# A change to a kernel

A Trainium2 kernel in Tile for eight cores. Each change is traced through the code before it is run; then its result is given, and at the end why.

## The inputs

From the reference program:

~~~python
kernel_name = 'mk_xattn_ffn_d1_seqx_r8_0e5efb'
~~~

The reference program's inputs, by name, type and shape, before any split over the cores:

~~~text
x: bfloat16 [16, 128, 256]
ctx_2048: bfloat16 [16, 128, 256]
mask_Bx1x2048_fk1: bfloat16 [16, 1, 256]
L0_xattn_Wq: bfloat16 [128, 128]
L0_xattn_bq: bfloat16 [128]
L0_xattn_Wk: bfloat16 [128, 128]
L0_xattn_bk: bfloat16 [128]
L0_xattn_Wv: bfloat16 [128, 128]
L0_xattn_bv: bfloat16 [128]
L0_ffn_w_norm: bfloat16 [256]
L0_ffn_w_gv: bfloat16 [2048, 256]
L0_ffn_w_out: bfloat16 [256, 1024]
~~~

## The kernel

This version passes the check below. Lines that stand in the diff are not repeated here, as marked.

~~~python
import math
import concourse.bass as bass
import concourse.tile as tile
from concourse import mybir
from concourse.libnrt import PhysicalAddress
from concourse.replica_groups import get_dma_mask_from_physical
from concourse.masks import make_identity
BF = mybir.dt.bfloat16
F16 = mybir.dt.float16
F32 = mybir.dt.float32
ALU = mybir.AluOpType
ACTF = mybir.ActivationFunctionType
AX = mybir.AxisListType
CORES = ("core_a", "core_b", "hbm")
ALL = [list(range(8))]
EPS = 1e-5
MAGIC = 1536.0
NOK = 68 * 128 - 0.5
ISQ = 1.0 / math.sqrt(8.0)
def input_shard_spec():
    return {
        "x": (CORES, None, None),
        "ctx_2048": (CORES, None, None),
        "mask_Bx1x2048_fk1": (CORES, None, None),
        "L0_ffn_w_gv": (CORES, None),
        "L0_ffn_w_out": (None, CORES),
    }
def kernel(tc, ins, outs):
    nc = tc.nc
    out = outs[0]
    et = mybir.EngineType
    order = {et.PE, et.DVE, et.Activation, et.Pool, et.SP}
    with (
        tc.manual_schedule(engines=order),
        tc.sbuf_pool(name="const", bufs=1) as cp,
# ... lines 36 to 42 stand in the diff
        wq = cp.tile([128, 128], BF, name="wq")
        wk = cp.tile([128, 128], BF, name="wk")
# ... lines 45 to 58 stand in the diff
        nc.scalar.dma_start(out=c_sb[:, 0, :], in_=c_in[:, 0, :])
        nc.sync.dma_start(out=wgv[:], in_=ins["L0_ffn_w_gv"][:, :].rearrange("(k p) d -> p k d", p=128))
        nc.sync.dma_start(out=wo[:], in_=ins["L0_ffn_w_out"][:, :].rearrange("(k p) h -> p k h", p=128))
        nc.sync.dma_start(out=wv[:], in_=ins["L0_xattn_Wv"][:, :])
        nc.sync.dma_start(out=c_sb[:, 1, :], in_=c_in[:, 1, :])
# ... lines 64 to 71 stand in the diff
        nc.gpsimd.dma_start(out=bk[:], in_=ins["L0_xattn_bk"][:].rearrange("(p o) -> p o", o=1))
        pw = cp.tile([128, 4], F32, name="pw")
        nc.vector.memset(pw[:], -0.5)
        nc.vector.memset(pw[:, 1:2], 0.5)
        ones = cp.tile([128, 128], F32, name="ones")
        nc.vector.memset(ones[:], 2.0 ** -19)
        magic = cp.tile([128, 1], F32, name="magic")
        nc.vector.memset(magic[:], MAGIC)
# ... lines 80 to 86 stand in the diff
        ones_bf = cp.tile([128, 128], BF, name="ones_bf")
        nc.gpsimd.memset(ones_bf[:], 1.0)
        ident16 = cp.tile([128, 128], F16, name="ident16")
        nc.vector.tensor_copy(ident16[:], ident[:])
        mjf = cp.tile([128, 4], F32, name="mjf")
        nc.vector.reduce_sum(mjf[:], ident[:].rearrange("p (g j d) -> p j g d", g=4, j=4), axis=AX.XY)
        nc.vector.memset(kg[:, 0], 0.0)
        st = cp.tile([128, 2, 6], F32, name="st")
        mv = cp.tile([128, 2, 2], F32, name="mv")
        vps = cp.tile([128, 2], F32, name="vps")
        rst = cp.tile([128, 2], F32, name="rst")
        xn = cp.tile([128, 2, 256], F16, name="xn")
# ... lines 99 to 106 stand in the diff
            else:
                eng.tensor_copy(wt[:], pt[:])
        kf = cp.tile([128, 256], F16, name="kf")
        qm = cp.tile([128, 2, 4, 256], F16, name="qm")
        q_sb = cp.tile([128, 256], F16, name="q_sb")
        v_sb = cp.tile([128, 4, 16, 9], F16, name="v_sb")
        bq32 = cp.tile([128, 1], F32, name="bq32")
        bqj = cp.tile([128, 4], F32, name="bqj")
        bk32 = cp.tile([128, 1], F32, name="bk32")
        ms32 = cp.tile([128, 4], F32, name="ms32")
        dm = cp.tile([128, 4, 128], F16, name="dm")
        wall = cp.tile([128, 8, 512], BF, name="wall")
        wall2 = cp.tile([128, 8, 256], BF, name="wall2")
        mw = cp.tile([128, 2], F32, name="mw")
        mwe = cp.tile([128, 1], F32, name="mwe")
        wnf = cp.tile([128, 256], F32, name="wnf")
        wraw = cp.tile([128, 768], BF, name="wraw")
# ... lines 124 to 135 stand in the diff
            with tc.collective(replica_groups=ALL, shared_outs=[dst], sems=1) as cc:
                (recv,) = cc.sems
# ... lines 138 to 144 stand in the diff
        def vprep_ev(pv):
            nc.vector.tensor_tensor(
                v_sb[:, :, :, 0:8], pv[:].rearrange("p i (h d) -> p i h d", h=16),
                ms32[:].unsqueeze(2).unsqueeze(3).broadcast_to([128, 4, 16, 8]), ALU.mult)
            nc.vector.tensor_copy(v_sb[:, :, :, 8], ms32[:].unsqueeze(2).broadcast_to([128, 4, 16]))
        def w_flip():
            pw6 = pm.tile([128, 6, 128], BF, name="pw6", tag="mm")
            for d in range(2):
                for k in range(2):
                    nc.tensor.transpose(pw6[:, 2 * d + k, :], wgv[:, k, d * 128 : d * 128 + 128], ident[:])
            for k in range(2):
                nc.tensor.transpose(pw6[:, 4 + k, :], wo[:, k, :], ident[:])
            nc.vector.tensor_copy(wraw[:], pw6[:].rearrange("p a b -> p (a b)"))
        thr = cp.tile([128, 2], F32, name="thr")
        nthr = cp.tile([128, 2], F32, name="nthr")
        wneg = cp.tile([128, 768], BF, name="wneg")
        wqt = cp.tile([128, 768], BF, name="wqt")
        def w_mean():
            pws = pm.tile([128, 16], F32, name="pws", tag="mm")
            nc.tensor.matmul(pws[:], ones[:], wsall[:].rearrange("p r f -> p (r f)"), start=True, stop=True)
            tot = cp.tile([128, 2], F32, name="tot")
            nc.vector.reduce_sum(tot[:], pws[:].rearrange("p (r f) -> p f r", f=2), axis=AX.X)
            nc.vector.tensor_scalar(tot[:, 1:2], tot[:, 1:2], 2.0, None, ALU.mult)
            nc.vector.tensor_scalar(nthr[:], tot[:], EPS, -0.5, ALU.max, ALU.mult)
            nc.vector.tensor_scalar(thr[:], tot[:], EPS, 0.5, ALU.max, ALU.mult)
            nc.vector.tensor_scalar(mw[:], tot[:], EPS, None, ALU.max)
            nc.vector.tensor_scalar(mwe[:], tot[:, 0:1], EPS, EPS, ALU.max, ALU.mult)
        def w_quant(i):
            lo, hi = ((0, 512), (512, 768))[i]
            nc.vector.tensor_scalar(wneg[:, lo:hi], wraw[:, lo:hi], nthr[:, i : i + 1], -1.0, ALU.is_lt, ALU.mult)
            nc.vector.scalar_tensor_tensor(wqt[:, lo:hi], wraw[:, lo:hi], thr[:, i : i + 1], wneg[:, lo:hi], ALU.is_gt, ALU.add)
            gather((wall, wall2)[i][:], wqt[:, lo:hi])
        okc = cp.tile([128, 68], BF, name="okc")
        okn = cp.tile([1, 2], F32, name="okn")
        okj = cp.tile([1, 68], F32, name="okj")
        flag = cp.tile([1, 1], mybir.dt.int32, name="flag")
        def check_den(b):
            r = rdens[b][:].rearrange("p t h -> p (t h)")
            c = okc[:, 32 * b : 32 * b + 32]
            lo = wp.tile([128, 32], BF, name="lo")
            nc.gpsimd.tensor_scalar(lo[:], r, 1e-35, None, ALU.is_ge)
            nc.gpsimd.tensor_scalar(c, r, 1e25, None, ALU.is_le)
            nc.gpsimd.tensor_tensor(c, c, lo[:], ALU.mult)
        def check_mask():
            one = cp.tile([128, 4], BF, name="one")
            nc.gpsimd.tensor_scalar(one[:], ms32[:], 1.0, None, ALU.is_equal)
# ... lines 191 to 197 stand in the diff
            nc.gpsimd.tensor_scalar(flag[:], okn[:, 0:1], NOK, None, ALU.is_lt)
        rdens = {}
        o_all = [cp.tile([128, 8, 256], BF, name=f"o_all{b}") for b in range(2)]
        x1s = {}
        pos = {}
# ... lines 203 to 209 stand in the diff
                    h = 4 * (2 * gp + gi) + 2 * jp + ji
                    for t in range(2):
                        for k in range(2):
                            nc.tensor.matmul(
# ... lines 214 to 220 stand in the diff
        def finish_attn(b):
            po = pos[b]
            rden = wp.tile([128, 2, 16], F32, name="rden")
            nc.vector.reciprocal(rden[:], po[:, :, :, 8])
            rdens[b] = rden
            at = wp.tile([128, 2, 128], F16, name="at")
            nc.vector.tensor_tensor(
                at[:].rearrange("p t (h d) -> p t h d", h=16), po[:, :, :, 0:8],
                rden[:].unsqueeze(3).broadcast_to([128, 2, 16, 8]), ALU.mult)
            ats[b] = at
        def x1_mm(b):
            for t in range(2):
# ... lines 233 to 242 stand in the diff
                self.mv2 = self.t([128, 2], "mv2")
                nc.vector.bn_stats(st2[:], px[:])
                nc.vector.bn_aggr(self.mv2[:], st2[:])
                z = self.t([128, 2], "z")
# ... lines 247 to 271 stand in the diff
                    nc.tensor.transpose(self.pqt[:, d, :], self.q16[:, d, :], ident16[:])
            def qflip(self):
                self.qT = self.t([128, 2, 128], "qT", BF)
                nc.vector.tensor_scalar(self.qT[:], self.pqt[:], MAGIC, None, ALU.subtract)
            def scales(self):
                rfs = self.t([128, 1], "rfs")
# ... lines 278 to 285 stand in the diff
                nc.vector.tensor_scalar(r1[:], self.rs[:], 1.0, None, ALU.add)
                nm = self.t([128, 1], "nm")
                nc.vector.scalar_tensor_tensor(nm[:], self.mv2[:, 0:1], -1.0, self.rs[:], ALU.mult, ALU.mult)
                self.base = self.t([128, 256], "base")
                if eng is nc.scalar:
# ... lines 291 to 351 stand in the diff
            for gi in range(2):
                nc.tensor.matmul(
                    ps[:, gi], kg[:, b, 2 * gp + gi, k * 128 : k * 128 + 128],
                    qm[:, b, 2 * jp : 2 * jp + 2, :], start=True, stop=True)
            e = ep.tile([128, 2, 2, 256], BF, name="e", tag="e")
            nc.scalar.activation(e[:], ps[:], ACTF.Exp, scale=ISQ)
            es[b, jp, gp, k] = e
        def ln_stats(b):
            nc.vector.bn_stats(st[:, b, :], x_sb[:, b, :])
            nc.vector.bn_aggr(mv[:, b, :], st[:, b, :])
            nc.vector.tensor_scalar(vps[:, b : b + 1], mv[:, b, 1:2], EPS, None, ALU.add)
            nc.gpsimd.tensor_tensor(rst[:, b : b + 1], vps[:, b : b + 1], pw[:, 0:1], ALU.pow)
        ln_stats(0)
        nc.vector.tensor_copy(bk32[:], bk[:])
        nc.vector.tensor_copy(bq32[:], bq[:])
        nc.gpsimd.tensor_tensor(bqj[:], mjf[:], bq32[:].broadcast_to([128, 4]), ALU.mult)
        warm(20)
        flip(wq, wqT, nc.scalar)
        warm(1)
# ... lines 371 to 379 stand in the diff
                eng.activation(kg[r, 0, g, :], pk2[r, :], ACTF.Identity, bias=bk32[r, :], scale=1.0)
            else:
                eng.tensor_scalar(kg[r, 0, g, :], pk[r, :], bk32[r, :], None, ALU.add)
        k_group(0, nc.scalar)
        k_group(1, nc.vector)
        nc.vector.tensor_scalar(qm[:, 0, 0, :], pq[:], bq32[:], mjf[:, 0:1], ALU.add, ALU.mult)
        nc.scalar.activation(qm[:, 0, 1, :], pq2[:], ACTF.Identity, bias=bqj[:, 1:2], scale=mjf[:, 1:2])
        nc.scalar.activation(
            junk[:], wgv[:].rearrange("p a b -> p (a b)"), ACTF.Abs, accum_out=wsum[:, 0:1])
# ... lines 389 to 395 stand in the diff
        unit(0, 0, 0, 1)
        pv = vprep_mm()
        nc.gpsimd.memset(kg[:, 1], 0.0)
        ln_stats(1)
        for j in (2, 3):
            nc.vector.tensor_scalar(qm[:, 0, j, :], pq[:], bq32[:], mjf[:, j : j + 1], ALU.add, ALU.mult)
        nc.vector.tensor_copy(ms32[:], ms[:])
# ... lines 403 to 424 stand in the diff
            nc.vector.tensor_scalar(qm[:, 1, j, :], q_sb[:], mjf[:, j : j + 1], None, ALU.mult)
# ... lines 426 to 506 stand in the diff
            nc.vector.tensor_scalar(k32[:], pk[:], bk32[:], None, ALU.add)
            pq = q_mm(b)
            q32 = wp.tile([128, 256], F32, name="q32")
            nc.vector.tensor_scalar(q32[:], pq[:], bq32[:], None, ALU.add)
# ... lines 511 to 521 stand in the diff
                nc.vector.tensor_scalar(m2[:, t, :], pms[:], ms32[:, 2 * b + t : 2 * b + t + 1], None, ALU.mult)
                nc.vector.tensor_scalar(neg[:, t, :], m2[:, t, :], -1.0, 1e6, ALU.add, ALU.mult)
            at = wp.tile([128, 2, 128], F16, name="at")
            for h in range(16):
                qh = wp.tile([128, 256], F32, name="qh")
                nc.vector.tensor_scalar(qh[:], q32[:], hind[:, h : h + 1], None, ALU.mult)
                for t in range(2):
                    pd = pm.tile([128, 256], F32, name="pd", tag="mm")
                    nc.tensor.matmul(pd[:], qh[:, t * 128 : t * 128 + 128], k32[:], start=True, stop=True)
                    d = wp.tile([128, 256], F32, name="d")
                    nc.vector.scalar_tensor_tensor(d[:], pd[:], ISQ, m2[:, t, :], ALU.mult, ALU.mult)
                    nc.vector.tensor_tensor(d[:], d[:], neg[:, t, :], ALU.add)
                    nmax = wp.tile([128, 1], F32, name="nmax")
                    nc.vector.tensor_reduce(nmax[:], d[:], axis=AX.X, op=ALU.max)
                    nc.vector.tensor_scalar(nmax[:], nmax[:], -1.0, None, ALU.mult)
                    ex = wp.tile([128, 256], F32, name="ex")
                    den = wp.tile([128, 1], F32, name="den")
                    nc.scalar.activation(ex[:], d[:], ACTF.Exp, bias=nmax[:], accum_out=den[:])
                    nc.vector.tensor_tensor(ex[:], ex[:], m2[:, t, :], ALU.mult)
                    nc.vector.reciprocal(den[:], den[:])
                    pe = pm.tile([128, 2, 128], F32, name="pe", tag="mm")
                    for k in range(2):
                        nc.tensor.transpose(pe[:, k, :], ex[:, k * 128 : k * 128 + 128], ident32[:])
                    eT = wp.tile([128, 2, 128], F32, name="eT")
                    nc.vector.tensor_copy(eT[:], pe[:])
                    pa = pm.tile([128, 8], F32, name="pa", tag="mm")
# ... lines 548 to 558 stand in the diff
            ident32 = cp.tile([128, 128], F32, name="ident32")
# ... lines 560 to 583 stand in the diff
                chip = [PhysicalAddress.from_phys(me - me % 8 + p, node_id=arm.node_id_4) for p in range(8)]
                rank = arm.logical % 8
                (root,) = [pa for pa in chip if pa.to_logical() == arm.logical - rank]
                for b, f in enumerate((f0, f1)):
                    cc.remote_dma(
                        o_all[b][:, rank, :], f.ob[:], remote_sem=cc.sems[b], pid=root.pnc, routing_id=root.rid,
                        dma_engine_mask=get_dma_mask_from_physical(me, root.phys))
                    if rank == 0:
                        n = sum(get_dma_mask_from_physical(pa.phys, me).bit_count() for pa in chip)
                        cc.wait_inc(cc.sems[b], n, acquire=[o_all[b][:]])
                        nc.sync.dma_start(out=out[:, :, :].rearrange("(r b) c t -> b c r t", b=2)[b], in_=o_all[b][:])
~~~

## The check

Each version is built for the chip and then run in the instruction-level simulator with its race detector on. The run must end, and the outputs must be finite and agree with the reference within bounds. A version can fail by a data race, a semaphore race, a deadlock, NaN or inf, wrong values, a read of memory that it has not written, or a refusal by the build. The simulator fills memory that was never written with NaN and refuses most reads of bytes that still belong to an earlier tile. Tile gives a tile its slot at its first write; tiles of one tag take their slots in the order in which the code first writes them, while other ready work may be reordered; a deadlock over slots is found when the kernel is built. The race detector takes semaphore waits and drains, with what follows from them, as order. Queue order serves between TensorE's matmuls and transposes, except in the row-tile case below; on another engine it does not order a compute instruction's write after an earlier compute instruction's read, whatever the distance. It also counts as data races, when nothing orders them, two engines on one PSUM bank and 32-partition quadrant, reads included; two matmuls from different row tiles of one tiling mode into one bank and quadrant; and two Pool instructions in which different Q7 cores both read or both write the same 16 partitions, the cores being counted from each operand's start partition. A wait on an engine's compute instruction covers its earlier compute instructions. Most reads of SBUF or PSUM bytes last written under another tensor's name are refused, padding included.

## Change 1, to the kernel above

~~~diff
--- before.py
+++ after.py
@@ -36,7 +36,8 @@
         tc.sbuf_pool(name="work", bufs=2) as wp,
         tc.sbuf_pool(name="exps", bufs=6) as ep,
         tc.psum_pool(name="pbig", bufs=2) as pb,
-        tc.psum_pool(name="pmm", bufs=4) as pm,
+        tc.psum_pool(name="pmm", bufs=2) as pm,
+        tc.psum_pool(name="pone", bufs=1) as p1,
     ):
         x_sb = cp.tile([128, 2, 256], BF, name="x_sb")
         c_sb = cp.tile([128, 2, 256], BF, name="c_sb")
@@ -45,14 +46,16 @@
         wv = cp.tile([128, 128], BF, name="wv")
         bq = cp.tile([128, 1], BF, name="bq")
         bk = cp.tile([128, 1], BF, name="bk")
-        bv = cp.tile([1, 128], BF, name="bv")
+        bv = cp.tile([128, 128], BF, name="bv")
         ms = cp.tile([128, 4], BF, name="ms")
-        mrow = cp.tile([1, 2, 256], BF, name="mrow")
+        mrow = cp.tile([128, 2, 256], BF, name="mrow")
         wn = cp.tile([128, 256], BF, name="wn")
         wgv = cp.tile([128, 2, 256], BF, name="wgv")
         wo = cp.tile([128, 2, 128], BF, name="wo")
         x_in = ins["x"][:, :, :].rearrange("b c t -> c b t")
         c_in = ins["ctx_2048"][:, :, :].rearrange("b c t -> c b t")
+        nc.vector.memset(bv[:], 0.0)
+        nc.vector.memset(mrow[:], 0.0)
         nc.sync.dma_start(out=x_sb[:, 0, :], in_=x_in[:, 0, :])
         nc.scalar.dma_start(out=wq[:], in_=ins["L0_xattn_Wq"][:, :])
         nc.sync.dma_start(out=wk[:], in_=ins["L0_xattn_Wk"][:, :])
@@ -64,8 +67,8 @@
         nc.sync.dma_start(out=ms[:], in_=ins["mask_Bx1x2048_fk1"][:, 0, :].rearrange("b (k p) -> p (b k)", p=128))
         nc.sync.dma_start(out=x_sb[:, 1, :], in_=x_in[:, 1, :])
         nc.sync.dma_start(out=wn[:], in_=ins["L0_ffn_w_norm"][:].partition_broadcast(128))
-        nc.sync.dma_start(out=bv[:], in_=ins["L0_xattn_bv"][:].rearrange("(o p) -> o p", o=1))
-        nc.sync.dma_start(out=mrow[:], in_=ins["mask_Bx1x2048_fk1"][:, :, :].rearrange("b o t -> o b t"))
+        nc.sync.dma_start(out=bv[0:1, :], in_=ins["L0_xattn_bv"][:].rearrange("(o p) -> o p", o=1))
+        nc.sync.dma_start(out=mrow[0:1], in_=ins["mask_Bx1x2048_fk1"][:, :, :].rearrange("b o t -> o b t"))
         ident = cp.tile([128, 128], BF, name="ident")
         make_identity(nc, ident[:])
         nc.gpsimd.dma_start(out=bq[:], in_=ins["L0_xattn_bq"][:].rearrange("(p o) -> p o", o=1))
@@ -80,7 +83,7 @@
         nmagic = cp.tile([128, 1], F32, name="nmagic")
         nc.vector.memset(nmagic[:], -MAGIC)
         kg = cp.tile([128, 2, 4, 256], F16, name="kg")
-        wu = pb.tile([128, 512], F32, name="wu", tag="big")
+        wu = p1.tile([128, 512], F32, name="wu", tag="po")
         def warm(n):
             for _ in range(n):
                 nc.tensor.matmul(wu[:, 0:128], ident[:], ident[:], start=True, stop=True)
@@ -99,8 +102,8 @@
         wqT = cp.tile([128, 128], BF, name="wqT")
         wkT = cp.tile([128, 128], BF, name="wkT")
         wvT = cp.tile([128, 128], BF, name="wvT")
-        def flip(w, wt, eng):
-            pt = pm.tile([128, 128], BF, name="pt", tag="mm")
+        def flip(w, wt, eng, pool=pm, tag="mm"):
+            pt = pool.tile([128, 128], BF, name="pt", tag=tag)
             nc.tensor.transpose(pt[:], w[:], ident[:])
             if eng is nc.scalar:
                 eng.copy(wt[:], pt[:])
@@ -124,12 +127,12 @@
         wsum = cp.tile([128, 2], F32, name="wsum")
         wsall = cp.tile([128, 8, 2], F32, name="wsall")
         junk = cp.tile([128, 512], BF, name="junk")
-        def k_mm(b):
-            pk = pm.tile([128, 256], F32, name="pk", tag="mm")
+        def k_mm(b, pool=pm, tag="mm"):
+            pk = pool.tile([128, 256], F32, name="pk", tag=tag)
             nc.tensor.matmul(pk[:], wkT[:], c_sb[:, b, :], start=True, stop=True)
             return pk
-        def q_mm(b):
-            pq = pm.tile([128, 256], F32, name="pq", tag="mm")
+        def q_mm(b, pool=pm, tag="mm"):
+            pq = pool.tile([128, 256], F32, name="pq", tag=tag)
             nc.tensor.matmul(pq[:], wqT[:], xn[:, b, :], start=True, stop=True)
             return pq
         def gather(dst, src):
@@ -138,7 +141,7 @@
                 n = cc.remote_dma_broadcast_einops(dst, src, remote_sem=recv, repeat="R p f -> S p R f")
                 cc.wait_inc(recv, n, acquire=[dst])
         def vprep_mm():
-            pv = pm.tile([128, 4, 128], F32, name="pv", tag="mm")
+            pv = p1.tile([128, 4, 128], F32, name="pv", tag="px")
             for i in range(4):
                 nc.tensor.matmul(pv[:, i, :], c_sb[:, i // 2, (i % 2) * 128 : (i % 2) * 128 + 128], wvT[:], start=True, stop=True)
             return pv
@@ -191,7 +194,7 @@
             nc.gpsimd.tensor_scalar(okc[:, 64:68], ms32[:], 0.0, None, ALU.is_equal)
             nc.gpsimd.tensor_tensor(okc[:, 64:68], okc[:, 64:68], one[:], ALU.add)
         def check_mm():
-            pok = pm.tile([128, 68], F32, name="pok", tag="mm")
+            pok = p1.tile([128, 68], F32, name="pok", tag="px")
             nc.tensor.matmul(pok[:], ones_bf[:], okc[:], start=True, stop=True)
             nc.scalar.activation(okj[:], pok[0:1, :], ACTF.Copy, accum_out=okn[:, 0:1])
         def check_flag():
@@ -203,7 +206,7 @@
         es = {}
         def pv_mm(b, jp, gp):
             if b not in pos:
-                pos[b] = pm.tile([128, 2, 16, 9], F32, name="po", tag="mm")
+                pos[b] = p1.tile([128, 2, 16, 9], F32, name="po", tag="po")
             po = pos[b]
             for gi in range(2):
                 for ji in range(2):
@@ -214,7 +217,7 @@
                                 po[:, t, h, :], es[b, jp, gp, k][:, gi, ji, t * 128 : t * 128 + 128],
                                 v_sb[:, 2 * b + k, h, :], start=(k == 0), stop=(k == 1))
         def x_add(b):
-            px = pm.tile([128, 256], F32, name="px", tag="mm")
+            px = p1.tile([128, 256], F32, name="px", tag="px")
             x1s[b] = px
             nc.tensor.matmul(px[:], ident[:], x_sb[:, b, :], start=True, stop=False)
             nc.tensor.matmul(px[:], bv[:], mrow[:, b, :], start=False, stop=False)
@@ -233,10 +236,13 @@
                 nc.tensor.matmul(x1s[b][:, t * 128 : t * 128 + 128], ats[b][:, t, :], dm[:, 2 * b + t, :], start=False, stop=(t == 1))
         ats = {}
         class Ffn:
-            def __init__(self, b, ob=None):
-                self.b, self.p, self.g, self.ob = b, {}, {}, ob
+            def __init__(self, b, tiles=None):
+                self.b, self.p, self.g = b, {}, {}
+                self.tiles = {} if tiles is None else tiles
             def t(self, shape, name, dt=F32):
-                return wp.tile(shape, dt, name=name)
+                if name not in self.tiles:
+                    self.tiles[name] = wp.tile(shape, dt, name=name)
+                return self.tiles[name]
             def stats(self):
                 px = x1s[self.b]
                 st2 = self.t([128, 6], "st2")
@@ -247,25 +253,25 @@
                 nc.vector.tensor_scalar(z[:, 0:1], self.mv2[:, 1:2], 1.0 + EPS, EPS * EPS, ALU.mult, ALU.add)
                 self.si = self.t([128, 1], "si")
                 nc.gpsimd.tensor_tensor(self.si[:], z[:, 0:1], pw[:, 1:2], ALU.pow)
-                nc.vector.tensor_scalar(z[:, 1:2], self.mv2[:, 1:2], EPS, None, ALU.add)
-                self.rs = self.t([128, 1], "rs")
-                nc.gpsimd.tensor_tensor(self.rs[:], z[:, 1:2], pw[:, 0:1], ALU.pow)
                 xw = self.t([128, 256], "xw")
                 nc.vector.scalar_tensor_tensor(xw[:], px[:], self.mv2[:, 0:1], wnf[:], ALU.subtract, ALU.mult)
                 mx = self.t([128, 1], "mx")
                 nc.vector.tensor_reduce(mx[:], xw[:], axis=AX.X, op=ALU.max, apply_absolute_value=True)
+                nc.vector.tensor_scalar(z[:, 1:2], self.mv2[:, 1:2], EPS, None, ALU.add)
+                self.rs = self.t([128, 1], "rs")
+                nc.gpsimd.tensor_tensor(self.rs[:], z[:, 1:2], pw[:, 0:1], ALU.pow)
+                mh = self.t([128, 1], "mh")
+                nc.vector.tensor_scalar(mh[:], mx[:], self.si[:], 1.0 / 127.0, ALU.max, ALU.mult)
                 s = self.t([128, 1], "s")
                 nc.vector.reciprocal(s[:], self.si[:])
-                mh = self.t([128, 1], "mh")
-                nc.vector.tensor_scalar(mh[:], mx[:], self.si[:], 1.0 / 127.0, ALU.max, ALU.mult)
+                ch = self.t([128, 1], "ch")
+                nc.vector.reciprocal(ch[:], mh[:])
                 sw = self.t([128, 1], "sw")
                 nc.vector.tensor_scalar(sw[:], s[:], mwe[:], None, ALU.mult)
-                ch = self.t([128, 1], "ch")
-                nc.vector.reciprocal(ch[:], mh[:])
+                self.q16 = self.t([128, 2, 128], "q16", F16)
+                nc.vector.tensor_scalar(self.q16[:].rearrange("p a b -> p (a b)"), xw[:], ch[:], MAGIC, ALU.mult, ALU.add)
                 self.a = self.t([128, 1], "a")
                 nc.vector.tensor_scalar(self.a[:], mh[:], sw[:], None, ALU.mult)
-                self.q16 = self.t([128, 2, 128], "q16", F16)
-                nc.vector.tensor_scalar(self.q16[:].rearrange("p a b -> p (a b)"), xw[:], ch[:], MAGIC, ALU.mult, ALU.add)
             def qflip_pe(self):
                 self.pqt = pm.tile([128, 2, 128], F16, name="pqt", tag="mm")
                 for d in range(2):
@@ -278,8 +284,9 @@
                 nc.vector.reciprocal(rfs[:], self.a[:])
                 self.hm = self.t([128, 1], "hm")
                 nc.vector.tensor_scalar(self.hm[:], self.a[:], mw[:, 1:2], None, ALU.mult)
-                self.fu = self.t([128, 1], "fu")
-                nc.vector.tensor_scalar(self.fu[:], rfs[:], EPS, None, ALU.mult)
+                self.u = self.t([128, 1025], "u")
+                self.mu2 = self.t([128, 2], "mu2")
+                nc.vector.tensor_scalar(self.u[:, 1024:1025], rfs[:], EPS, None, ALU.mult)
             def base_(self, eng):
                 px = x1s[self.b]
                 r1 = self.t([128, 1], "r1")
@@ -291,61 +298,69 @@
                     nc.scalar.activation(self.base[:], px[:], ACTF.Identity, bias=nm[:], scale=r1[:])
                 else:
                     nc.vector.tensor_scalar(self.base[:], px[:], r1[:], nm[:], ALU.mult, ALU.add)
-            def gv(self, kind, n):
-                pool, tag = ((pm, "mm"), (pb, "big"))[kind if self.b else 1]
-                if self.b or kind == 0:
-                    p = pool.tile([128, 512] if self.b else [128, 2, 512], F32, name="pgv", tag=tag)
-                    self.pair = p
-                p = p[:] if self.b else self.pair[:, kind, :]
-                self.p[kind, n] = p
+            def gv(self, kind, n, pool, tag):
+                p = pool.tile([128, 512], F32, name="pgv", tag=tag)
+                self.p[kind, n] = p[:]
                 r0 = 2 * n + 4 * (1 - kind)
                 for d in range(2):
                     nc.tensor.matmul(
-                        p.rearrange("p (r o) -> p r o", r=2), self.qT[:, d, :],
+                        p[:].rearrange("p (r o) -> p r o", r=2), self.qT[:, d, :],
                         wall[:, r0 : r0 + 2, d * 256 : d * 256 + 256], start=(d == 0), stop=(d == 1))
             def silu(self, n):
                 self.g[n] = self.t([128, 512], f"g{n}")
                 nc.scalar.activation(self.g[n][:], self.p[0, n], ACTF.Silu, scale=self.a[:])
             def gate(self, n):
-                if n == 0:
-                    self.u = self.t([128, 2, 512], "u")
-                    self.mu2 = self.t([128, 2], "mu2")
-                nc.vector.tensor_tensor(self.u[:, n, :], self.g[n][:], self.p[1, n], ALU.mult)
-            def umax(self, n):
-                nc.vector.tensor_reduce(self.mu2[:, n : n + 1], self.u[:, n, :], axis=AX.X, op=ALU.max, apply_absolute_value=True)
+                nc.vector.tensor_tensor(self.u[:, 512 * n : 512 * n + 512], self.g[n][:], self.p[1, n], ALU.mult)
+            def umax(self, n, pool=False):
+                hi = (512, 1025)[n]
+                src = self.u[:, 512 * n : hi]
+                if pool:
+                    w = 256
+                    tr = self.t([128, 256], "tr")
+                    nc.gpsimd.tensor_tensor(tr[:], src[:, 0:256], src[:, 256:512], ALU.abs_max)
+                    while w > 64:
+                        w //= 2
+                        nc.gpsimd.tensor_tensor(tr[:, 0:w], tr[:, 0:w], tr[:, w : 2 * w], ALU.abs_max)
+                    src = tr[:, 0:w]
+                self.usrc = src
+                if not pool:
+                    self.umax_end(n, src)
+            def umax_end(self, n, src=None):
+                src = self.usrc if src is None else src
+                nc.vector.tensor_reduce(self.mu2[:, n : n + 1], src, axis=AX.X, op=ALU.max, apply_absolute_value=True)
             def uscale(self):
-                mu = self.t([128, 1], "mu")
-                nc.vector.tensor_scalar(mu[:], self.mu2[:, 0:1], self.mu2[:, 1:2], self.fu[:], ALU.max, ALU.max)
                 self.muc = self.t([128, 1], "muc")
-                nc.vector.tensor_scalar(self.muc[:], mu[:], 1.0 / 127.0, None, ALU.mult)
+                nc.vector.tensor_scalar(self.muc[:], self.mu2[:, 0:1], self.mu2[:, 1:2], 1.0 / 127.0, ALU.max, ALU.mult)
                 self.cu = self.t([128, 1], "cu")
                 nc.vector.reciprocal(self.cu[:], self.muc[:])
+            def sfin(self):
+                self.sf = self.t([128, 1], "sf")
+                nc.vector.tensor_scalar(self.sf[:], self.muc[:], self.hm[:], None, ALU.mult)
             def uquant(self, n, eng):
-                if n == 0:
-                    self.u16 = self.t([128, 2, 512], "u16", F16)
+                self.u16 = self.t([128, 2, 512], "u16", F16)
+                src = self.u[:, 512 * n : 512 * n + 512]
                 if eng is nc.scalar:
-                    nc.scalar.activation(self.u16[:, n, :], self.u[:, n, :], ACTF.Identity, bias=magic[:], scale=self.cu[:])
+                    nc.scalar.activation(self.u16[:, n, :], src, ACTF.Identity, bias=magic[:], scale=self.cu[:])
                 else:
-                    nc.vector.tensor_scalar(self.u16[:, n, :], self.u[:, n, :], self.cu[:], MAGIC, ALU.mult, ALU.add)
-            def uflip(self, n, eng):
-                if n == 0:
-                    self.uT = self.t([128, 8, 128], "uT", BF)
-                put = pm.tile([128, 4, 128], F16, name="put", tag="mm")
+                    eng.tensor_scalar(self.u16[:, n, :], src, self.cu[:], MAGIC, ALU.mult, ALU.add)
+            def uflip_pe(self, n, pool, tag):
+                self.put = self.put if n else {}
+                put = pool.tile([128, 4, 128], F16, name="put", tag=tag)
                 for i in range(4):
                     nc.tensor.transpose(put[:, i, :], self.u16[:, n, i * 128 : i * 128 + 128], ident16[:])
+                self.put[n] = put
+            def uflip(self, n, eng):
+                self.uT = self.t([128, 8, 128], "uT", BF)
                 if eng is nc.scalar:
-                    nc.scalar.activation(self.uT[:, 4 * n : 4 * n + 4], put[:], ACTF.Identity, bias=nmagic[:], scale=1.0)
+                    nc.scalar.activation(self.uT[:, 4 * n : 4 * n + 4], self.put[n][:], ACTF.Identity, bias=nmagic[:], scale=1.0)
                 else:
-                    nc.vector.tensor_scalar(self.uT[:, 4 * n : 4 * n + 4], put[:], MAGIC, None, ALU.subtract)
-            def final_pe(self):
-                self.sf = self.t([128, 1], "sf")
-                nc.vector.tensor_scalar(self.sf[:], self.muc[:], self.hm[:], None, ALU.mult)
-                self.pf = pm.tile([128, 256], F32, name="pf", tag="mm")
+                    nc.vector.tensor_scalar(self.uT[:, 4 * n : 4 * n + 4], self.put[n][:], MAGIC, None, ALU.subtract)
+            def final_pe(self, pool, tag):
+                self.pf = pool.tile([128, 256], F32, name="pf", tag=tag)
                 for n in range(8):
                     nc.tensor.matmul(self.pf[:], self.uT[:, n, :], wall2[:, n, :], start=(n == 0), stop=(n == 7))
             def final(self):
-                if self.ob is None:
-                    self.ob = self.t([128, 256], "ob", BF)
+                self.ob = self.t([128, 256], "ob", BF)
                 nc.vector.scalar_tensor_tensor(self.ob[:], self.pf[:], self.sf[:], self.base[:], ALU.mult, ALU.add)
         def unit(b, jp, gp, k):
             ps = pb.tile([128, 2, 2, 256], F32, name="ps", tag="big")
@@ -371,9 +386,9 @@
         flip(wk, wkT, nc.scalar)
         warm(3)
         pk = k_mm(0)
-        pk2 = k_mm(0)
+        pk2 = k_mm(0, pb, "big")
         nc.vector.tensor_scalar(xn[:, 0, :], x_sb[:, 0, :], mv[:, 0, 0:1], rst[:, 0:1], ALU.subtract, ALU.mult)
-        pq, pq2 = q_mm(0), q_mm(0)
+        pq2, pq = q_mm(0, pb, "big"), q_mm(0)
         def k_group(g, eng):
             r = slice(32 * g, 32 * g + 32)
             if eng is nc.scalar:
@@ -389,7 +404,7 @@
         nc.vector.tensor_reduce(wsum[:, 1:2], wo[:].rearrange("p a b -> p (a b)"), axis=AX.X, op=ALU.add, apply_absolute_value=True)
         gather(wsall[:], wsum[:])
         warm(5)
-        flip(wv, wvT, nc.vector)
+        flip(wv, wvT, nc.vector, p1, "px")
         k_group(2, nc.vector)
         k_group(3, nc.vector)
         unit(0, 0, 0, 0)
@@ -403,22 +418,23 @@
         vprep_ev(pv)
         unit(0, 0, 1, 0)
         w_flip()
-        pk1 = k_mm(1)
         for i in range(2):
             nc.gpsimd.tensor_scalar(dm[:, i, :], ident16[:], ms32[:, i : i + 1], None, ALU.mult)
         nc.gpsimd.tensor_scalar(wnf[:], wn[:], 1.0 / EPS, None, ALU.mult)
         nc.vector.tensor_scalar(xn[:, 1, :], x_sb[:, 1, :], mv[:, 1, 0:1], rst[:, 1:2], ALU.subtract, ALU.mult)
+        unit(0, 0, 1, 1)
+        pk1 = k_mm(1)
         nc.vector.tensor_scalar(kf[:], pk1[:], bk32[:], None, ALU.add)
         for g in range(4):
             r = slice(32 * g, 32 * g + 32)
             nc.gpsimd.tensor_copy(kg[r, 1, g, :], kf[r, :])
-        unit(0, 0, 1, 1)
+        unit(0, 1, 0, 0)
         pv_mm(0, 0, 0)
-        unit(0, 1, 0, 0)
+        unit(0, 1, 0, 1)
         w_mean()
         w_quant(0)
         pq1 = q_mm(1)
-        unit(0, 1, 0, 1)
+        unit(0, 1, 1, 0)
         pv_mm(0, 0, 1)
         nc.vector.tensor_scalar(q_sb[:], pq1[:], bq32[:], None, ALU.add)
         for j in range(4):
@@ -426,81 +442,82 @@
         w_quant(1)
         for i in range(2, 4):
             nc.gpsimd.tensor_scalar(dm[:, i, :], ident16[:], ms32[:, i : i + 1], None, ALU.mult)
-        unit(0, 1, 1, 0)
+        unit(0, 1, 1, 1)
         x_add(0)
-        unit(0, 1, 1, 1)
+        unit(1, 0, 0, 0)
         pv_mm(0, 1, 0)
-        unit(1, 0, 0, 0)
         unit(1, 0, 0, 1)
         pv_mm(0, 1, 1)
         finish_attn(0)
         unit(1, 0, 1, 0)
+        unit(1, 0, 1, 1)
         x1_mm(0)
         f0, f1 = Ffn(0), Ffn(1)
         f0.stats()
         check_den(0)
         check_mask()
-        unit(1, 0, 1, 1)
+        f0.base_(nc.vector)
+        f0.scales()
         pv_mm(1, 0, 0)
         unit(1, 1, 0, 0)
         unit(1, 1, 0, 1)
         pv_mm(1, 0, 1)
+        unit(1, 1, 1, 0)
         f0.qflip_pe()
         f0.qflip()
-        f0.scales()
-        f0.base_(nc.vector)
-        unit(1, 1, 1, 0)
-        x_add(1)
         unit(1, 1, 1, 1)
         pv_mm(1, 1, 0)
-        f0.gv(0, 0)
+        f0.gv(0, 0, pm, "mm")
+        x_add(1)
         pv_mm(1, 1, 1)
         finish_attn(1)
         check_den(1)
-        f0.gv(1, 0)
         f0.silu(0)
+        f0.gv(1, 0, pm, "mm")
+        f0.gv(0, 1, pb, "big")
+        f0.silu(1)
         x1_mm(1)
-        f0.gv(0, 1)
-        f0.gv(1, 1)
-        f0.silu(1)
         f1.stats()
-        wu = pm.tile([128, 512], F32, name="wu2", tag="mm")
-        warm(10)
+        f0.gv(1, 1, pb, "big")
+        f0.gate(0)
+        f0.umax(0, pool=True)
         f1.qflip_pe()
+        f1.base_(nc.scalar)
+        f1.qflip()
         check_mm()
         check_flag()
-        f1.base_(nc.scalar)
-        f0.gate(0)
-        f1.qflip()
-        f1.gv(0, 0)
+        f1.scales()
+        f0.gate(1)
+        f1.gv(0, 0, p1, "po")
         f1.silu(0)
-        f1.gv(1, 0)
-        f0.gate(1)
-        f1.gv(0, 1)
+        f1.gv(1, 0, pm, "mm")
+        f1.gv(0, 1, pb, "big")
         f1.silu(1)
-        f1.gv(1, 1)
-        f0.umax(0)
+        f1.gv(1, 1, pb, "big")
         f0.umax(1)
-        f1.scales()
+        f0.umax_end(0, f0.tiles["tr"][:, 0:64])
         f0.uscale()
         f0.uquant(0, nc.scalar)
         f0.uquant(1, nc.scalar)
         f1.gate(0)
+        f1.gate(1)
+        f0.uflip_pe(0, pm, "mm")
         f0.uflip(0, nc.scalar)
+        f0.uflip_pe(1, p1, "px")
         f0.uflip(1, nc.scalar)
-        f1.gate(1)
-        f0.final_pe()
         f1.umax(0)
         f1.umax(1)
+        f0.final_pe(p1, "po")
         f1.uscale()
         f1.uquant(0, nc.vector)
-        f1.uquant(1, nc.vector)
+        f1.uquant(1, nc.scalar)
+        f0.sfin()
         f0.final()
-        bad = nc.values_load(flag[0:1, 0:1], min_val=0, max_val=1)
+        f1.uflip_pe(0, pm, "mm")
+        f1.uflip_pe(1, pb, "big")
         f1.uflip(0, nc.vector)
         f1.uflip(1, nc.scalar)
-        f1.final_pe()
-        f1.final()
+        f1.sfin()
         def slow_attn(b):
             pk = k_mm(b)
             k32 = wp.tile([128, 256], F32, name="k32")
@@ -511,11 +528,11 @@
             pv = pm.tile([128, 2, 128], F32, name="pv", tag="mm")
             for i in range(2):
                 nc.tensor.matmul(pv[:, i, :], c_sb[:, b, i * 128 : i * 128 + 128], wvT[:], start=True, stop=False)
-                nc.tensor.matmul(pv[:, i, :], ones_bf[0:1, :], bv[:], start=False, stop=True)
+                nc.tensor.matmul(pv[:, i, :], ones_bf[0:1, :], bv[0:1, :], start=False, stop=True)
             v32 = wp.tile([128, 2, 128], F32, name="v32")
             nc.vector.tensor_copy(v32[:], pv[:])
             pms = pm.tile([128, 256], F32, name="pms", tag="mm")
-            nc.tensor.matmul(pms[:], ones_bf[0:1, :], mrow[:, b, :], start=True, stop=True)
+            nc.tensor.matmul(pms[:], ones_bf[0:1, :], mrow[0:1, b, :], start=True, stop=True)
             m2 = wp.tile([128, 2, 256], F32, name="m2")
             neg = wp.tile([128, 2, 256], F32, name="neg")
             for t in range(2):
@@ -548,11 +565,12 @@
                     for k in range(2):
                         nc.tensor.matmul(pa[:], eT[:, k, :], v32[:, k, 8 * h : 8 * h + 8], start=(k == 0), stop=(k == 1))
                     nc.vector.tensor_scalar(at[:, t, 8 * h : 8 * h + 8], pa[:], den[:], None, ALU.mult)
-            px = pm.tile([128, 256], F32, name="px", tag="mm")
+            px = p1.tile([128, 256], F32, name="px", tag="px")
             nc.tensor.matmul(px[:], ident[:], x_sb[:, b, :], start=True, stop=False)
             for t in range(2):
                 nc.tensor.matmul(px[:, t * 128 : t * 128 + 128], at[:, t, :], ident16[:], start=False, stop=(t == 1))
             x1s[b] = px
+        bad = nc.values_load(flag[0:1, 0:1], min_val=0, max_val=1)
         with tc.If(bad, preferred_fallthrough_block=False):
             hind = cp.tile([128, 16], F32, name="hind")
             nc.vector.reduce_sum(hind[:], ident[:].rearrange("p (h d) -> p h d", h=16), axis=AX.X)
@@ -560,24 +578,29 @@
             nc.vector.tensor_copy(ident32[:], ident[:])
             for b, f in enumerate((f0, f1)):
                 slow_attn(b)
-                s = Ffn(b, f.ob)
+                s = Ffn(b, f.tiles)
                 s.stats()
                 s.base_(nc.vector)
                 s.qflip_pe()
                 s.qflip()
                 s.scales()
                 for n in range(2):
-                    s.gv(0, n)
-                    s.gv(1, n)
+                    s.gv(0, n, pm, "mm")
+                    s.gv(1, n, pm, "mm")
                     s.silu(n)
                     s.gate(n)
                     s.umax(n)
                 s.uscale()
                 for n in range(2):
                     s.uquant(n, nc.vector)
+                    s.uflip_pe(n, pm, "mm")
                     s.uflip(n, nc.vector)
-                s.final_pe()
-                s.final()
+                s.sfin()
+                if b == 0:
+                    s.final_pe(pm, "mm")
+                    s.final()
+        f1.final_pe(p1, "px")
+        f1.final()
         with tc.collective(replica_groups=ALL, shared_outs=[o_all[0][:], o_all[1][:]], sems=2) as cc:
             for arm in tc.SwitchCoreId([et.Pool, et.SP], n=128):
                 me = int(arm) % 128
~~~

### Trace

1. The diff, in its order.
 - Pools: `pm` goes from 4 bufs to 2, and `p1` is added with tags "po" and "px".
 - `bv` and `mrow` grow to 128 partitions, with memsets; DMAs fill row 0.
 - `wu`, `po`, `px`, `pv`, `pok`, one `pt`, `pk2` and `pq2` change PSUM tags.
 - `Ffn` keeps tiles by name, and the slow path receives `f.tiles`.
 - `stats` is reordered. `fu` becomes column 1024 of a 1025-wide `u`.
 - `gv` takes a pool. `umax` may fold on Pool through a new `tr`.
 - `uflip` and the final step are split.
 - Units move earlier. `values_load` moves down, and `f1.final_pe` and `f1.final` follow the `If`.

2. PSUM space. `ps` [128,2,2,256] F32 is 4 KiB, two banks; two bufs take 4 banks. `pm` takes 2, "po" and "px" one each: 4+2+2 = 8, the bank count that the Trainium skill's PSUM page gives. `po` is 2·16·9·4 = 1152 bytes and `put` is 4·128·2 = 1024 bytes. Everything in a one-bank slot fits.

3. Does the K=128 bias matmul read unwritten rows? `nc.vector.memset(bv[:], 0.0)` and `nc.vector.memset(mrow[:], 0.0)` write all rows before the row-0 DMAs, and the overlap makes each DMA wait. Rows 1 to 127 contribute 0·0. The slow path uses `bv[0:1, :]` against `ones_bf[0:1, :]`, so K=1 matches on both sides. Nothing unwritten is met.

4. Tag "mm", two slots, in first-write order: pt(wq), pt(wk), pk, pq, pw6, pk1, pws, pq1, f0.pqt, f0.gv(0,0), f0.gv(1,0), f1.pqt, f1.gv(1,0), f0.put0, f1.put0.
 - pk and pq follow the two scalar copies.
 - pw6 needs pk gone: its last reader `k_group(3, nc.vector)` precedes `w_flip`. pq's last readers are the j=2,3 `qm` writes, also earlier.
 - f0.gv(1,0) needs f0.pqt gone: `f0.qflip()` is earlier.
 - f1.pqt needs gv(0,0) gone: `f0.silu(0)` is earlier.
 - f1.gv(1,0) follows `f0.gate(0)` and `f1.qflip()`.
 - f0.put0 finds f1.pqt's slot or the one freed by `f1.gate(0)`.
 - f1.put0 follows `f0.uflip(0, nc.scalar)`.
 Every wait points backwards in program order.

5. Tags "po" and "px".
 - "po": wu (last `warm(5)`), po0, po1, f1.gv(0,0), f0.pf. po1 starts at `pv_mm(1, 0, 0)`, after `finish_attn(0)`. f1.gv(0,0) follows `finish_attn(1)`. f0.pf follows `f1.silu(0)`.
 - "px": pt(wv), pv, px0, px1, pok, f0.put1, slow px twice, f1.pf. px1 starts at `x_add(1)`; px0's readers, `f0.stats()` and `f0.base_(nc.vector)`, are earlier. pok follows `f1.base_(nc.scalar)`. put1 follows the `okj` activation. The `If` and f1.pf follow `f1`'s earlier reads and `f0.uflip(1, nc.scalar)`.
 No cycle.

6. Tag "big": pk2, pq2, the sixteen `ps`, f0.gv(0,1), f0.gv(1,1), f1.gv(0,1), f1.gv(1,1), f1.put1. pk2 is read by `k_group(0, nc.scalar)` and pq2 by the scalar `qm` write, both before the first unit. f1.gv(0,1) needs `f0.silu(1)`; f1.gv(1,1) needs `f0.gate(1)`; put1 needs an f1 reader (`f1.silu(1)` or `f1.gate(1)`). All are printed earlier.

7. Does moving the units overrun six `e` slots? Five units precede `pv_mm(0, 0, 0)`, which frees two. Units 6 and 7 make five live; `pv_mm(0, 0, 1)` leaves three. Units 8 and 9 make five again; after `pv_mm(0, 1, 0)` and unit 10 there are four, and two after `pv_mm(0, 1, 1)`. Units 11 and 12 give four before `pv_mm(1, 0, 0)`. The end holds u13 to u16. The maximum is five. The batch-1 units come after the `kg[r, 1, g, :]` copies and the `qm[:, 1, j, :]` writes.

8. Is the 1025th column right? `scales` writes `self.u[:, 1024:1025]` with rfs·EPS, positive, and `umax(1)` spans 512 to 1025. f0.scales and f1.scales both precede their `umax(1)`; so does `s.scales()`. The new `uscale` takes max(mu0, mu1)/127, equal to the old three-way max. `uquant(1)` reads 512 to 1023 only.

9. The Pool fold: `tr` = abs_max(u[0:256], u[256:512]); w = 128 folds 256 columns to 128; w = 64 folds to 64 and the loop stops. `f0.umax_end(0, f0.tiles["tr"][:, 0:64])` reads exactly that. Operands are F32 in SBUF, so the Trainium skill's ban on Pool touching PSUM is not met. Producer and consumer partitions agree, so each Q7 core reads its own rows, and each fold's read of the former output carries a wait. Is `abs_max` accepted on Pool? The Trainium skill does not say; this stays a small open point. `mu2[:, 0:1]` is written before `f0.uscale()`.

10. Shared tiles across the `If`. `s = Ffn(b, f.tiles)` returns the same tile objects, so the branch overwrites `uT`, `sf` and `base` of f1 in place. `f1.final_pe(p1, "px")` then reads `self.uT`, and `f1.final` reads `self.sf` and `self.base`: either version is complete. For b = 0, `s.final()` rewrites f0's `ob`. For b = 1, `ob` is first written after the `If`, once. Two Ffn objects per name fit `bufs=2`. `x1s` being replaced does not touch f1's later reads. `self.u16` and `self.uT` are fetched twice, but the dictionary gives one tile.

11. Bank sharing between engines: px1 is read by DVE in `f1.stats` and by ACT in `base_`. These accesses to one tile are serialized. pk with pk2, and pq with pq2, lie in different tiles, so ACT and DVE read separate banks. Accumulation: `x_add` and `x1_mm` keep their bank alone in "px", so no foreign start clears its bits.

12. `stats` order: `ch` needs `mh`, `q16` needs `ch`, `a` needs `mh` and `sw`; each is written before use. SBUF growth is 2 KiB for `tr` and a few bytes for `u`.

13. Weighing: no slot wait points forward, no value is changed beyond reordering, and every new read has a writer. The riskiest new access is f1's final after the conditional; `self.tiles[name]`, giving one tile to both paths, closes it. The residue is the Pool `abs_max`. The forecast is a pass.

Verdict before the run: it passes the check (chance of passing: 84 in 100).

### Result

The version was refused by the build.

~~~text
AssertionError: tensor_tensor on nc.gpsimd: abs_max with in0 dt.float32, in1 dt.float32 and out dt.float32 has no Pool-engine datapath: with a floating-point out the Pool engine runs only pow, or add, subtract and mult on floating-point inputs (neuron-cc: NCC_IBIR766 "the Pool engine only supports pow/add/subtract/mult for float TensorTensor", or NCC_IXCG966 / NCC_IXCG083 when in0 is a 32- or 64-bit integer); use nc.vector.tensor_tensor
~~~

## Trying a fix

Step 9 raised whether Pool takes `abs_max` but left it open. The message settles it: with a dt.float32 output, Pool `tensor_tensor` runs only pow, add, subtract and mult. `f0.umax(0, pool=True)` reaches `nc.gpsimd.tensor_tensor(tr[:], ..., ALU.abs_max)`, the first such line, and the `while` loop would issue two more, at w = 128 and w = 64; the old `umax` used one vector reduce. The fold needs an engine with this maximum. Pool's permitted arithmetic offers no direct replacement, so both printed lines move to `nc.vector`, which the message names. The fold, `tr` and the later `umax_end` stay as the change arranged them.

~~~diff
--- before.py
+++ after.py
@@ -318,8 +318,8 @@
                     w = 256
                     tr = self.t([128, 256], "tr")
-                    nc.gpsimd.tensor_tensor(tr[:], src[:, 0:256], src[:, 256:512], ALU.abs_max)
+                    nc.vector.tensor_tensor(tr[:], src[:, 0:256], src[:, 256:512], ALU.abs_max)
                     while w > 64:
                         w //= 2
-                        nc.gpsimd.tensor_tensor(tr[:, 0:w], tr[:, 0:w], tr[:, w : 2 * w], ALU.abs_max)
+                        nc.vector.tensor_tensor(tr[:, 0:w], tr[:, 0:w], tr[:, w : 2 * w], ALU.abs_max)
                     src = tr[:, 0:w]
                 self.usrc = src
~~~

All three executed folds leave Pool, so the refused operation is gone. Widths 256, 128 and 64 leave the maximum magnitude in the 64 columns that `umax_end` reads. Each in-place write meets its own first operand at the same columns and stays apart from the second. No tile or slot is added. The remaining risk is a separate fault hidden by the refusal, chiefly in the new slot orders or the tiles shared across the `If`; a pass is likelier. Chance of passing: 80 in 100.

The patched version stopped with an error in the simulator.

~~~text
concourse.bass_interp.WorkerFailure: Worker process crashed during simulation: 1 (exit code 1), 2 (exit code 1), 3 (exit code 1), 4 (exit code 1), 5 (exit code 1), 6 (exit code 1), 7 (exit code 1), 8 (exit code 1)
Worker 1 raised NotImplementedError: DVE TensorTensor wait:S[DVE_88]>=84 out=[dt.float32@tr_663_set:[[256, 128], [1, 256]]] in=[dt.float32@u_513_set:[[1025, 128], [1, 256]], dt.float32@u_513_set+256:[[1025, 128], [1, 256]]] op=AluOpType.abs_max  update:S[DVE_88]++1 layer=timed_kernel: abs_max has no VectorE implementation on trn2 (neuron-cc rejects it); use GpSimd
(The other workers' errors are in this exception's `raised`, and on stderr.)
~~~

### A second try, on top of the first

The first try cured the build refusal, but its patch fell short: its target engine cannot run the operation either. Worker 1 reports a DVE TensorTensor reading `u` at columns 0 and 256 and writing 256 columns of `tr`, with `abs_max` unimplemented on VectorE. That is the first fold line as patched; the in-place folds repeat the slip. The advice to use GpSimd meets the first run's refusal of float inputs and output, so this elementwise fold has no home on either engine. Only the fold is at fault. `tensor_reduce` with `ALU.max` and `apply_absolute_value=True`, already used by `umax_end`, takes the same maximum directly from `u`. One such reduce at the late place of `umax_end` keeps the postponed order and the 1025-column span.

~~~diff
--- before.py
+++ after.py
@@ -312,20 +312,7 @@
             def gate(self, n):
                 nc.vector.tensor_tensor(self.u[:, 512 * n : 512 * n + 512], self.g[n][:], self.p[1, n], ALU.mult)
-            def umax(self, n, pool=False):
+            def umax(self, n):
                 hi = (512, 1025)[n]
                 src = self.u[:, 512 * n : hi]
-                if pool:
-                    w = 256
-                    tr = self.t([128, 256], "tr")
-                    nc.vector.tensor_tensor(tr[:], src[:, 0:256], src[:, 256:512], ALU.abs_max)
-                    while w > 64:
-                        w //= 2
-                        nc.vector.tensor_tensor(tr[:, 0:w], tr[:, 0:w], tr[:, w : 2 * w], ALU.abs_max)
-                    src = tr[:, 0:w]
-                self.usrc = src
-                if not pool:
-                    self.umax_end(n, src)
-            def umax_end(self, n, src=None):
-                src = self.usrc if src is None else src
                 nc.vector.tensor_reduce(self.mu2[:, n : n + 1], src, axis=AX.X, op=ALU.max, apply_absolute_value=True)
             def uscale(self):
@@ -481,5 +468,4 @@
         f0.gv(1, 1, pb, "big")
         f0.gate(0)
-        f0.umax(0, pool=True)
         f1.qflip_pe()
         f1.base_(nc.scalar)
@@ -496,5 +482,5 @@
         f1.gv(1, 1, pb, "big")
         f0.umax(1)
-        f0.umax_end(0, f0.tiles["tr"][:, 0:64])
+        f0.umax(0)
         f0.uscale()
         f0.uquant(0, nc.scalar)
~~~

No printed line uses `abs_max` any more. `f0.umax(0)` reads columns 0 to 511, written by `f0.gate(0)`, and fills `mu2[:, 0:1]` before `f0.uscale()`; `f0.umax(1)` still includes column 1024. Removing `tr` frees 2 KiB and touches no PSUM slot. The second run got past the build, so no slot deadlock was found there. A data race or wrong value past the stopping point remains possible, but a pass is more likely. Chance of passing: 85 in 100.

The patched version passed the check.

The pass confirms that the patch cures the fault for the check; the patched version was not run on a chip. It gives up the Pool fold and `tr`, and with them Pool's share of f0's first maximum. The late place stays: `f0.umax(0)` follows `f0.umax(1)`. The single-argument `umax` also serves the branch under the `If`, and no other printed line needs mending.

## Why change 1 failed

Two rules decide the case, both from the messages. For a floating-point output, Pool `tensor_tensor` runs only pow, or add, subtract and mult on floating-point inputs. `abs_max` has no VectorE implementation on trn2, so changing the engine and keeping the operation cannot help. The second message's "use GpSimd" does not lift the first rule: `self.t` defaults to `dt=F32`, and both `u` and `tr` are made without another dtype.

Before the change these lines were protected because `umax` issued no elementwise maximum. It took each half of `u` with `nc.vector.tensor_reduce`, `op=ALU.max` and `apply_absolute_value=True`, which takes magnitudes within the reduction. The other printed Pool `tensor_tensor` calls use `ALU.pow`, `ALU.mult` or `ALU.add`, all on the allowed list.

On a chip. The build refuses this version, so no program exists and nothing reaches a chip.

The trace in hindsight. Step 9 went wrong. It settled memory space and Q7 cores, then asked "Is `abs_max` accepted on Pool?" and left it as "a small open point"; step 13 carried it as "The residue" and still forecast a pass. Memory placement was checked where the operation and its dtypes decided. The printed code gave a warning: no other printed Pool `tensor_tensor` uses `abs_max`.

The first try repeated the slip on another engine: it took the advice to use `nc.vector.tensor_tensor` as proof that VectorE has this operation. The patched version uses a reduction form that the kernel already ran.

Step 4 lists 15 first writes on "mm" and leaves out those of the slow path, a gap without bearing on the result. Step 7's count of at most five live `e` tiles holds.

To carry over. When a change puts an elementwise step into a Pool `tensor_tensor`, check the ALU operation with its dtypes against what Pool runs: for a floating-point output, pow, or add, subtract and mult on floating-point inputs, as the message states. Before moving a refused operation to another engine, check that this engine has it too: a `tensor_tensor` with `abs_max` on float32 fails on both, while a VectorE `tensor_reduce` with `apply_absolute_value=True` gives the same maximum.
